# A change to a kernel

A Trainium2 kernel in raw Bass. Each change is traced through the code before it is run; then its result is given, and at the end why.

## The inputs

From the reference program:

~~~python
kernel_name = 'mk_gnn_resnorm_d2_gnn_r32_39ccb6'
~~~

The reference program's inputs, by name, type and shape:

~~~text
x: float32 [50000, 128]
src: int32 [25000]
dst: int32 [25000]
edge_attr_64: float32 [25000, 64]
L0_gnn_Wq: float32 [128, 128]
L0_gnn_bq: float32 [128]
L0_gnn_Wk: float32 [128, 128]
L0_gnn_bk: float32 [128]
L0_gnn_Wv: float32 [128, 128]
L0_gnn_bv: float32 [128]
L0_gnn_Wb: float32 [64, 1]
L0_gnn_bb: float32 [1]
L0_gnn_Wo: float32 [128, 128]
L0_gnn_bo: float32 [128]
L1_gnn_W: float32 [128, 128]
L1_gnn_a: float32 [256, 1]
~~~

## The kernel

This version passes the check below. Parts that the changes do not touch are left out, as marked.

~~~python
import concourse.bass as bass
from concourse import mybir
from contextlib import ExitStack
UNROLL = 4
class Step:
    def __init__(self, off, i=None):
        self.off, self.i = off, i
        self.u, self.w = off % 2, off % 4
        self.g = off if i is None else i * UNROLL + off
    def uses(self, ring):
        count = self.off // ring + 1
        return count if self.i is None else self.i * (UNROLL // ring) + count
    def back(self, k):
        return Step(self.off - k, self.i)
    def runs(self, groups):
        return self.i is not None or 0 <= self.off < groups
# ... lines 17 to 22 stand in the diff
    P = 128
    N, D = x.shape
    NE = src.shape[0]
    ED = edge_attr.shape[1]
    H = 8
    HD = D // H
    G = 4
    TILES = -(-NE // (P * G)) * G
    GROUPS = TILES // G
    EP = P * TILES
    LASTROW = NE - (P - 1) * TILES
    ROWS = (N // P // (GROUPS - 1))
# ... lines 35 to 39 left out
    GW = G * D
# ... lines 41 to 43 left out
    SKIP = 1e5
    SLOPE = 0.2
# ... lines 46 to 52 stand in the diff
        return a.rearrange("(p t) d -> p (t d)", p=P)
    def node_chunk(a, s):
        if s.i is None and s.off == 0:
# ... lines 56 to 59 left out
    with ExitStack() as ctx:
        def sb(name, shape, dt=fp32):
            return ctx.enter_context(nc.sbuf_tensor(name, shape, dt))
        def sem(name):
            return ctx.enter_context(nc.semaphore(name))
        def sems(name, ring):
            return [sem(f"{name}{u}") for u in range(ring)]
        bank = [ctx.enter_context(nc.psum_tensor(f"bank{i}", [P, 512], fp32)) for i in range(8)]
# ... lines 68 to 79 stand in the diff
        v_dst = sb("v_dst", [P, D])
# ... lines 81 to 92 left out
        at_last = sb("at_last", [P, TILES + 2 * G], i32)
        at_last2 = sb("at_last2", [P, TILES + 2 * G], i32)
# ... lines 95 to 99 left out
        edge_in = sb("edge_in", [P, TILES * ED])
# ... lines 101 to 103 left out
        xs = sb("xs", [P, 4, GW])
        xd = sb("xd", [P, 4, GW])
        xsT = sb("xsT", [P, 2, GW])
        xdT = sb("xdT", [P, 2, GW])
        qT = sb("qT", [P, GW])
        prodT = sb("prodT", [P, 2, GW])
# ... lines 110 to 123 left out
        share = sb("share", [P, TILES + G, H])
        ends = sb("ends", [P, 2, H])
# ... lines 126 to 133 stand in the diff
        dot4 = sb("dot4", [P, 4, G])
        yst = sb("yst", [P, G, 6])
# ... lines 136 to 142 left out
        att = sb("att", [P, TILES])
        max_p = sb("max_p", [P, 1])
        max_all = sb("max_all", [1, 1])
# ... lines 146 to 159 stand in the diff
        edges_in = sem("edges_in")
# ... lines 161 to 169 left out
        got_src, got_dst = sems("got_src", 4), sems("got_dst", 4)
# ... lines 171 to 177 stand in the diff
        node_var, node_std, node_ready, node_applied = (
            sem("node_var"), sem("node_std"), sem("node_ready"), sem("node_applied"))
        x1_stored, out_stored = sems("x1_stored", 2), sems("out_stored", 2)
        soft_chain, ends_ready, ends_T = sem("soft_chain"), sem("ends_ready"), sem("ends_T")
# ... lines 182 to 206 stand in the diff
        def wait(eng, s, value):
            if not isinstance(value, int) or value > 0:
                eng.wait_ge(s, value)
        def hold(eng, s, value):
            wait(eng, s, value)
            if not isinstance(value, int):
                eng.sem_inc(held_pool if eng is nc.gpsimd else held_dve, 1)
        def pipeline(eng, body, tail=0):
            for g in range(PEEL):
                body(Step(g))
            with eng.Fori(0, LOOPS, 1) as i:
                for off in range(PEEL, PEEL + UNROLL):
                    body(Step(off, i))
            for g in range(GROUPS, GROUPS + tail):
                body(Step(g))
        class Chain:
            def __init__(self, eng, s, per_step, step=None):
                self.eng, self.sem, self.per, self.k = eng, s, per_step, 0
                self.base = 0 if step is None else step.g * per_step
            def put(self, ins):
                self.k += 1
                assert self.per is None or self.k <= self.per
                ins.then_inc(self.sem, 1)
                return self.k
            def see(self, k):
                hold(self.eng, self.sem, self.base + k)
            def link(self, ins):
                self.see(self.put(ins))
        T = lambda a, u, t: a[:, u, t * D:(t + 1) * D]
        def all_done(eng, sems, each):
            for k, s in enumerate(sems):
                eng.wait_ge(s, 16 * each * ((GROUPS - 1 - k) // len(sems) + 1))
        @block.sync
        def _(sp):
            sp.wait_ge(zeroed, 1)
            sp.dma_start(dst_pad[0:1].rearrange("(a b) -> a b", a=1), sentinel[0:1, 0:1]).then_inc(pad_in, 16)
            sp.dma_start(dst_pad[NE + 1:EP + 2].rearrange("(a b) -> a b", a=1),
                         sentinel[0:1, 1:EP + 2 - NE]).then_inc(pad_in, 16)
# ... lines 245 to 254 left out
            sp.wait_ge(pad_in, 48)
# ... lines 256 to 266 stand in the diff
            sp.dma_start(edge_in[0:head, :], ev).then_inc(attr_in, 16)
            sp.dma_start(edge_in[head:P - 1, :], edge_attr[head * TILES:(P - 1) * TILES, :]
# ... lines 269 to 271 left out
            def stage2(s):
# ... lines 273 to 276 left out
                if b.runs(GROUPS):
                    wait(sp, got_dst[b.w], b.uses(4) * 16 * G)
                    sp.dma_start(edge_view(xd_rows)[:, bass.ds(b.g * GW, GW)], xd[:, b.w, :]).then_inc(xd_stored[b.w], 16)
# ... lines 280 to 285 stand in the diff
                if b.runs(GROUPS):
                    n = chunk_parts(b)
                    wait(sp, node_twice, b.g + 1)
# ... lines 289 to 298 stand in the diff
                    sp.dma_start(edge_view(x1d_rows)[:, bass.ds(b.g * GW, GW)], res[:, b.w, :]).then_inc(x1d_stored[b.w], 16)
# ... lines 300 to 314 stand in the diff
            all_done(sp, out_stored, 1)
            all_done(sp, e_scat, G)
            sp.wait_ge(f_scat, 16)
        @block.gpsimd
        def _(pool):
            pool.memset(sentinel[:, :], N).then_inc(built, 1)
            pool.wait_ge(built, 1)
            pool.memset(sentinel[:, 0:1], -1).then_inc(zeroed, 1)
# ... lines 323 to 336 stand in the diff
            pool.affine_select(out=head_sel[:, :], in_=head_sel[:, :], compare_op=ALU.is_ge, fill=0.0,
                               base=HD - 1, pattern=[[HD, H]], channel_multiplier=-1).then_inc(built, 1)
            def rows(tile, u, t):
                return tile[:, u, t * D:(t + 1) * D]
            def gather(tile, table, idx, u, t, done):
                pool.indirect_dma_start(out=rows(tile, u, t), out_offset=None, in_=table,
                                        in_offset=bass.IndirectOffsetOnAxis(ap=idx, axis=0))\
                    .then_inc(done, 16)
            def scatter(table, tile, idx, u, t, done):
                pool.indirect_dma_start(out=table, out_offset=bass.IndirectOffsetOnAxis(ap=idx, axis=0),
                                        in_=rows(tile, u, t), in_offset=None,
                                        bounds_check=N - 1, oob_is_err=False).then_inc(done, 16)
# ... lines 349 to 358 left out
            def stage4(s):
                hold(pool, c_applied, s.g + 1)
                for t in range(G):
                    scatter(x1_table, res, idx_slot[:, s.w, t:t + 1], s.w, t, c_scat[s.w])
            pipeline(pool, stage4)
            all_done(pool, c_scat, G)
# ... lines 365 to 371 stand in the diff
            gather_c = pool.indirect_dma_start(out=x1c[:, :], out_offset=None, in_=x1_table,
                                               in_offset=bass.IndirectOffsetOnAxis(ap=carry_idx[:, 0:1], axis=0))
            gather_c.then_inc(f_got, 16)
            all_done(pool, out_stored, 1)
            def stage7(s):
                hold(pool, e_applied, s.g + 1)
# ... lines 378 to 384 stand in the diff
        @block.tensor
        def _(pe):
            mm, tr = nc.tensor.matmul, nc.tensor.transpose
            pe.wait_ge(consts_in, 16 * 13)
            pe.wait_ge(built, 4)
            tr(bank[0][:, 0:P], w1[:, :], ident[:, :]).then_inc(w1T_done, 1)
            pe.wait_ge(w1T_sb, 1)
            pe.wait_ge(prep, 1)
# ... lines 393 to 425 stand in the diff
                tr(bank[0][0:H, P:2 * P], ends[:, 1, :], ident[:, :]).then_inc(ends_T, 1)
# ... lines 427 to 460 stand in the diff
            mm(bank[3][:, 0:1], ones[0:1, :], max_all[:, :], start=True, stop=True).then_inc(max_b, 1)
            pe.wait_ge(exp_done, 1)
            mm(bank[4][:, 0:1], ones[:, :], exp_sum[:, :], start=True, stop=True)
# ... lines 464 to 490 stand in the diff
            act.wait_ge(w1T_done, 1)
            fn(w1T[:, :], bank[0][:, 0:P], ACT.Copy).then_inc(w1T_sb, 1)
            def stage2(s):
                b = s.back(1)
                if b.runs(GROUPS):
# ... lines 496 to 498 left out
                    var = nmv[0:n, b.u, :, 1]
# ... lines 500 to 510 stand in the diff
                    fn(qT[:, :], bank[4][:, :], ACT.Identity, bias=bcol[:, 0:1]).then_inc(q_sb, 1)
                    wait(act, node_ready, b.g + 1)
                    wait(act, x1_stored[b.u], b.back(2).uses(2) * 16)
                    wait(act, node_twice, b.g - 1)
                    for r in range(ROWS):
                        cols = slice(r * D, (r + 1) * D)
# ... lines 517 to 522 stand in the diff
                act.wait_ge(args_ready, k + 1)
# ... lines 524 to 569 stand in the diff
            all_done(act, x1d_stored, 1)
            all_done(act, c_scat, G)
            def stage7(s):
                b = s.back(3)
# ... lines 574 to 595 stand in the diff
            fn(total[:, :], y[:, 0, 0:D], ACT.Identity, bias=ysc[:, 0, 1, 0:1], scale=ysc[:, 0, 0, 0:1])\
                .then_inc(f_act, 1)
        @block.vector
        def _(dve):
            v = nc.vector
            chain = Chain(dve, prep_chain, None)
# ... lines 602 to 609 left out
            v.memset(share[:, TILES:, :], 0.0)
            v.memset(carry_row[:, 1, 0:1], 0.0)
            dve.wait_ge(consts_in, 16 * 13)
# ... lines 613 to 618 stand in the diff
            v.tensor_scalar(dst_cl[:, :], cur, float(N - 1), None, ALU.min)
# ... lines 620 to 647 left out
            v.tensor_copy(v_dst[:, :], bank[1][:, D:2 * D]).then_inc(prep, 1)
            def fetch_indices(s, both, ready):
                at = bass.ds((s.g + 2) * G, G)
                w = (s.w + 2) % 4
                last = v.tensor_copy(idx_slot[:, w, 0:G], src_tab[:, at])
                if both:
                    last = v.tensor_copy(idx_slot[:, w, G:2 * G], dst_tab[:, at])
                last.then_inc(ready, 1)
            def stage2(s):
                b, d = s.back(1), s.back(2)
                if b.runs(GROUPS):
                    nb = chunk_parts(b)
                    fin = Chain(dve, node_fin_chain, 1, b)
                    k = nsc[0:nb, b.w, :, :]
# ... lines 662 to 671 stand in the diff
                        .then_inc(node_ready, 1)
                if s.runs(GROUPS):
                    wait(dve, got_src[d.w], d.uses(4) * 16 * G)
                    wait(dve, got_dst[d.w], d.uses(4) * 16 * G)
# ... lines 676 to 680 left out
                    yv = node_in[0:n, s.u, :].rearrange("p (r d) -> p r d", r=ROWS)
                    product = ec.put(v.tensor_tensor(mul, edge_in[:, cols].rearrange("p (t e) -> p t e", t=G),
                                                     wb_row[:, :].unsqueeze(1).to_broadcast([P, G, ED]), ALU.mult))
                    wait(dve, node_loaded[s.u], s.uses(2) * 16)
                    biased = c.put(v.tensor_tensor(yv, yv, bo_row[0:n, :].unsqueeze(1).to_broadcast([n, ROWS, D]),
                                                   ALU.add))
                    ec.see(product)
                    total_e = ec.put(v.tensor_reduce(edge_bias[:, s.w, 0, :], mul, AX, ALU.add))
                    c.see(biased)
# ... lines 690 to 695 stand in the diff
                if d.runs(GROUPS):
                    wait(dve, s_done, d.g + 1)
                    wait(dve, bias_ready, d.g + 1)
                    v.scalar_tensor_tensor(score[:, :, bass.ds(d.g * G, G)],
# ... lines 700 to 702 left out
                                           ALU.mult, ALU.add).then_inc(score_done, 1)
                if s.runs(GROUPS):
                    c.see(stats)
                    for r in range(ROWS):
                        last = v.bn_aggr(nmv[0:n, s.u, r, :], nst[0:n, r, :])
                    last.then_inc(node_var, 1)
                if d.runs(GROUPS):
                    nd = chunk_parts(d)
                    rows = lambda a: a[0:nd, d.u, :].rearrange("p (r d) -> p r d", r=ROWS)
                    wait(dve, node_applied, d.g + 1)
                    wait(dve, out_stored[d.u], d.back(2).uses(2) * 16)
# ... lines 714 to 747 left out
            v.tensor_tensor_scan(carry_row[:, 1, 1:P + 1], factor_row[:, :], bank[0][0:H, 0:P], 0.0,
                                 ALU.mult, ALU.add).then_inc(row_ready, 1)
# ... lines 750 to 754 left out
            v.tensor_tensor(share[:, 0:TILES, :].rearrange("p t h -> p h t"), run_sum[:, :, :], decay[:, :, :],
                            ALU.mult)\
                .then_inc(share_done, 1)
            def invert(b, chain_sem, std_ready, applied):
                c = Chain(dve, chain_sem, 1, b)
                wait(dve, std_ready, b.g + 1)
                wait(dve, applied, b.g - 1)
                c.put(v.reciprocal(ysc[:, b.u, 0, :], ystd[:, b.u, :]))
                return c
            def shift(b, c, stats_done):
# ... lines 765 to 777 stand in the diff
                    last = v.bn_aggr(ymv[:, b.u, t, :], yst[:, t, :])
                return last
            def dot(rows, vector, b, dot_sem):
                for t in range(G):
                    last = v.tensor_tensor_reduce(out=dots[:, t * D:(t + 1) * D], in0=T(rows, b.w, t), in1=vector[:, :],
                                                  scale=1.0, scalar=0.0, op0=ALU.mult, op1=ALU.add,
                                                  accum_out=dot4[:, b.w, t:t + 1])
                last.then_inc(dot_sem, 1)
            def keep_dots(scores, b, dot_sem, done):
# ... lines 787 to 819 stand in the diff
            fetch_indices(Step(-1), False, d_idx)
            def stage5(s):
                wait(dve, d_got[s.w], s.uses(4) * 16 * G)
                fetch_indices(s, False, d_idx)
                wait(dve, d_chain, s.g)
                dot(xs, v_src, s, d_chain)
                keep_dots(s_src, s, d_chain, d_done)
# ... lines 827 to 829 left out
            dve.wait_ge(d_done, GROUPS)
# ... lines 831 to 837 left out
            v.tensor_scalar(neg_max[:, :], bank[3][:, 0:1], -1.0, None, ALU.mult).then_inc(neg_ready, 1)
# ... lines 839 to 841 left out
            v.tensor_scalar(att[:, :], att[:, :], inv_sum[:, :], None, ALU.mult).then_inc(att_ready, 1)
            def stage7(s):
                a, b, i = s.back(1), s.back(2), s.back(3)
                rec, own = Chain(dve, r_chain, G, s), Chain(dve, own_chain, G, a)
                def running(t):
                    if not s.runs(GROUPS):
                        return
                    if t:
                        rec.see(t)
# ... lines 851 to 857 stand in the diff
                                                   T(xa, s.u, t), ALU.mult, ALU.add))
                def kept(t):
                    if a.runs(GROUPS):
                        wait(dve, own_chain, a.g * G + t)
                        own.put(v.scalar_tensor_tensor(part[:, :], T(agg, a.u, t),
                                                       first_last[:, bass.ds(a.g * G + t, 1)], part[:, :],
# ... lines 864 to 882 stand in the diff
                kept(1)
# ... lines 884 to 893 left out
            dve.wait_ge(f_pe, 1)
            v.tensor_tensor_scan(carryT[:, 1:P + 1], chunkrow[:, :], bank[4][:, 0:P], 0.0, ALU.mult, ALU.add)\
# ... lines 896 to 908 stand in the diff
_INS = ["x", "src", "dst", "edge_attr_64", "L0_gnn_Wq", "L0_gnn_bq", "L0_gnn_Wk", "L0_gnn_bk", "L0_gnn_Wv",
# ... lines 910 to 924 left out
~~~

## The check

Each version is built for the chip and then run in the instruction-level simulator with its race detector on. The run must end, and the outputs must be finite and agree with the reference within bounds. A version can fail by a data race, a semaphore race, a deadlock, NaN or inf, wrong values, a read of memory that it has not written, or a refusal by the build. The simulator fills memory that was never written with NaN and refuses most reads of bytes that still belong to an earlier tile.

## Change 1, to the kernel above

~~~diff
--- before.py
+++ after.py
@@ -17,6 +17,7 @@
 def gnn_kernel(nc, x, src, dst, edge_attr, Wq, bq, Wk, bk, Wv, bv, Wb, bb, Wo, bo, W1, a1, out):
     fp32 = mybir.dt.float32
     i32 = mybir.dt.int32
+    bf16 = mybir.dt.bfloat16
     ALU = mybir.AluOpType
     ACT = mybir.ActivationFunctionType
     AX = mybir.AxisListType.X
@@ -46,7 +47,8 @@
     CH = H * TILES
     xd_rows = nc.dram_tensor("xd_rows", (EP, D), fp32).ap()
     x1d_rows = nc.dram_tensor("x1d_rows", (EP, D), fp32).ap()
-    xs_rows = nc.dram_tensor("xs_rows", (EP, D), fp32).ap()
+    v_rows = nc.dram_tensor("v_rows", (EP, D), fp32).ap()
+    h_rows = nc.dram_tensor("h_rows", (EP, D), fp32).ap()
     x1_table = nc.dram_tensor("x1_table", (N, D), fp32).ap()
     dst_pad = nc.dram_tensor("dst_pad", (EP + 2,), i32)
     def edge_view(a):
@@ -68,12 +70,16 @@
         ident = sb("ident", [P, P])
         ones = sb("ones", [P, P])
         head_sel = sb("head_sel", [P, H])
-        expand = sb("expand", [G * H, G, D])
         wq, wk, wv, wo, w1, w1T = (sb(n, [P, D]) for n in ("wq", "wk", "wv", "wo", "w1", "w1T"))
-        bcol = sb("bcol", [P, 3])
+        bcol = sb("bcol", [P, 2])
         bb_col = sb("bb_col", [P, 1])
         wb_row = sb("wb_row", [P, ED])
-        bo_row = sb("bo_row", [P, D])
+        bias_rows = sb("bias_rows", [P, 2, D])
+        bias_high, bias_mid = sb("bias_high", [P, 2, D], bf16), sb("bias_mid", [P, 2, D], bf16)
+        bias_rest = sb("bias_rest", [P, 2, D])
+        bias_parts = sb("bias_parts", [96, 2, D], bf16)
+        ones_bf = sb("ones_bf", [96, P], bf16)
+        bo_row = bias_rows[:, 1, :]
         a_col = sb("a_col", [P, 2])
         a_wide = sb("a_wide", [P, 2, P])
         v_src = sb("v_src", [P, D])
@@ -126,8 +132,6 @@
         factor_row = sb("factor_row", [H, P])
         carry_row = sb("carry_row", [H, 2, P + 1])
         carry_in = sb("carry_in", [P, H])
-        share_slot = sb("share_slot", [P, 2, G * H])
-        shareT = sb("shareT", [G * H, 2, P])
         y = sb("y", [P, 2, GW])
         res = sb("res", [P, 4, GW])
         dots = sb("dots", [P, GW])
@@ -146,14 +150,14 @@
         neg_max = sb("neg_max", [P, 1])
         exp_sum = sb("exp_sum", [P, 1])
         inv_sum = sb("inv_sum", [P, 1])
-        vT, hT, xa, agg, aggT = (edge_in[:, k * 2 * GW:(k + 1) * 2 * GW].rearrange("p (u w) -> p u w", u=2)
-                                 for k in range(5))
+        hv, hT, xa, agg = (edge_in[:, k * 2 * GW:(k + 1) * 2 * GW].rearrange("p (u w) -> p u w", u=2)
+                           for k in range(4))
+        v_out, v_in, h_out, h_in = y, xs, xd, xs
         part = sb("part", [P, D])
         diag = sb("diag", [P, P])
         chunkrow = sb("chunkrow", [P, P])
         carryT = sb("carryT", [P, P + 1])
         total = sb("total", [P, D])
-        totalT = sb("totalT", [P, D])
         x1c = sb("x1c", [P, D])
         consts_in = sem("consts_in")
         pad_in = sem("pad_in")
@@ -171,7 +175,8 @@
         xT_done, xT_sb = sem("xT_done"), sem("xT_sb")
         qk_done, q_sb = sem("qk_done"), sem("q_sb")
         prod_done, s_done, score_done = sem("prod_done"), sem("s_done"), sem("score_done")
-        xd_stored = sems("xd_stored", 4)
+        xd_stored, v_stored = sems("xd_stored", 4), sems("v_stored", 2)
+        v_mm, v_sb = sem("v_mm"), sem("v_sb")
         node_twice, bias_ready = sem("node_twice"), sem("bias_ready")
         bias_chain, node_chain = sem("bias_chain"), sem("node_chain")
         node_loaded = sems("node_loaded", 2)
@@ -182,25 +187,22 @@
         row_ready, carry_T = sem("row_ready"), sem("carry_T")
         args_ready, exps_done = sem("args_ready"), sem("exps_done")
         share_done = sem("share_done")
-        xd_back = sems("xd_back", 4)
-        share_cp = sem("share_cp")
-        vx_T, vx_Tsb, shT_sb = sem("vx_T"), sem("vx_Tsb"), sem("shT_sb")
-        v_mm, v_sb, x_mm, h_done, o_mm = sem("v_mm"), sem("v_sb"), sem("x_mm"), sem("h_done"), sem("o_mm")
+        xd_back, v_back = sems("xd_back", 4), sems("v_back", 4)
+        hv_done, hv_T, hv_Tsb, o_mm = sem("hv_done"), sem("hv_T"), sem("hv_Tsb"), sem("o_mm")
         c_var, c_std, c_fin_chain, node_fin_chain = sem("c_var"), sem("c_std"), sem("c_fin_chain"), sem("node_fin_chain")
         e_var, e_std, e_fin_chain = sem("e_var"), sem("e_std"), sem("e_fin_chain")
         c_chain, c_stats, c_applied, sd_chain, sd_done = (
             sem("c_chain"), sem("c_stats"), sem("c_applied"), sem("sd_chain"), sem("sd_done"))
         c_y = sem("c_y")
         c_scat, x1d_stored = sems("c_scat", 4), sems("x1d_stored", 4)
-        d_idx, d_got, d_chain, d_done, xs_stored = sem("d_idx"), sems("d_got", 4), sem("d_chain"), sem("d_done"), sems("xs_stored", 4)
+        d_idx, d_got, d_chain, d_done = sem("d_idx"), sems("d_got", 4), sem("d_chain"), sem("d_done")
+        d_T, d_Tsb, h_mm, h_sb, h_stored = sem("d_T"), sem("d_Tsb"), sem("h_mm"), sem("h_sb"), sems("h_stored", 4)
         att_chain, max_col, max_T, max_one, max_b = (
             sem("att_chain"), sem("max_col"), sem("max_T"), sem("max_one"), sem("max_b"))
         neg_ready, exp_done, sum_b, att_ready = sem("neg_ready"), sem("exp_done"), sem("sum_b"), sem("att_ready")
-        xs_back, x1d_back = sems("xs_back", 4), sems("x1d_back", 4)
+        h_back, x1d_back = sems("h_back", 4), sems("x1d_back", 4)
         xa_done, r_chain, own_chain = sem("xa_done"), sem("r_chain"), sem("own_chain")
-        e_T, e_Tsb, e_mm, e_chain, e_stats, e_applied = (
-            sem("e_T"), sem("e_Tsb"), sem("e_mm"), sem("e_chain"), sem("e_stats"), sem("e_applied"))
-        e_y = sem("e_y")
+        e_y, e_chain, e_stats, e_applied = sem("e_y"), sem("e_chain"), sem("e_stats"), sem("e_applied")
         e_scat = sems("e_scat", 4)
         f_dve, f_pe, f_act, f_got, f_scat = sem("f_dve"), sem("f_pe"), sem("f_act"), sem("f_got"), sem("f_scat")
         block = ctx.enter_context(nc.Block())
@@ -256,11 +258,13 @@
             sp.dma_start(dst_raw[:, :], bass.AP(dst_pad, 0, [[TILES, P], [1, TILES + 2]])).then_inc(edges_in, 16)
             for tile, w in ((wq, Wq), (wk, Wk), (wv, Wv), (wo, Wo), (w1, W1)):
                 sp.dma_start(tile[:, :], w).then_inc(consts_in, 16)
-            for c, b in enumerate((bq, bk, bv)):
+            for c, b in enumerate((bq, bk)):
                 sp.dma_start(bcol[:, c:c + 1], b.rearrange("(p a) -> p a", a=1)).then_inc(consts_in, 16)
             sp.dma_start(bb_col[:, :], bb.rearrange("(p a) -> p a", a=1).to_broadcast([P, 1])).then_inc(consts_in, 16)
             sp.dma_start(wb_row[:, :], Wb.rearrange("e a -> a e").to_broadcast([P, ED])).then_inc(consts_in, 16)
-            sp.dma_start(bo_row[:, :], bo.rearrange("(a d) -> a d", a=1).to_broadcast([P, D])).then_inc(consts_in, 16)
+            for c, b in enumerate((bv, bo)):
+                sp.dma_start(bias_rows[:, c, :], b.rearrange("(a d) -> a d", a=1).to_broadcast([P, D]))\
+                    .then_inc(consts_in, 16)
             for c in range(2):
                 sp.dma_start(a_col[:, c:c + 1], a1[c * D:(c + 1) * D, :]).then_inc(consts_in, 16)
             ev = edge_attr[0:head * TILES, :].rearrange("(p t) e -> p (t e)", p=head)
@@ -280,6 +284,8 @@
                 b = s.back(2)
                 if b.runs(GROUPS):
                     n = chunk_parts(b)
+                    wait(sp, v_sb, b.g + 1)
+                    sp.dma_start(edge_view(v_rows)[:, bass.ds(b.g * GW, GW)], v_out[:, b.u, :]).then_inc(v_stored[b.u], 16)
                     wait(sp, node_applied, b.g + 1)
                     sp.dma_start(node_chunk(x1_table, b), node_x1[0:n, b.u, :]).then_inc(x1_stored[b.u], 16)
                 b = s.back(3)
@@ -289,10 +295,13 @@
                     sp.dma_start(node_chunk(out, b), node_out[0:n, b.u, :]).then_inc(out_stored[b.u], 16)
             pipeline(sp, stage2, 3)
             all_done(sp, xd_stored, 1)
+            all_done(sp, v_stored, 1)
             def stage4(s):
                 if s.runs(GROUPS):
                     wait(sp, c_y, s.g - 3)
                     sp.dma_start(xd[:, s.w, :], edge_view(xd_rows)[:, bass.ds(s.g * GW, GW)]).then_inc(xd_back[s.w], 16)
+                    wait(sp, hv_done, s.g - 3)
+                    sp.dma_start(v_in[:, s.w, :], edge_view(v_rows)[:, bass.ds(s.g * GW, GW)]).then_inc(v_back[s.w], 16)
                 b = s.back(5)
                 if b.runs(GROUPS):
                     wait(sp, c_applied, b.g + 1)
@@ -300,15 +309,17 @@
             sp.wait_ge(score_done, GROUPS)
             pipeline(sp, stage4, 5)
             def stage5(s):
-                wait(sp, d_got[s.w], s.uses(4) * 16 * G)
-                sp.dma_start(edge_view(xs_rows)[:, bass.ds(s.g * GW, GW)], xs[:, s.w, :]).then_inc(xs_stored[s.w], 16)
-            pipeline(sp, stage5)
-            all_done(sp, xs_stored, 1)
+                b = s.back(2)
+                if b.runs(GROUPS):
+                    wait(sp, h_sb, b.g + 1)
+                    sp.dma_start(edge_view(h_rows)[:, bass.ds(b.g * GW, GW)], h_out[:, b.w, :]).then_inc(h_stored[b.w], 16)
+            pipeline(sp, stage5, 2)
+            all_done(sp, h_stored, 1)
             all_done(sp, x1d_stored, 1)
             sp.wait_ge(d_done, GROUPS)
             def stage7(s):
                 wait(sp, xa_done, s.g - 3)
-                sp.dma_start(xs[:, s.w, :], edge_view(xs_rows)[:, bass.ds(s.g * GW, GW)]).then_inc(xs_back[s.w], 16)
+                sp.dma_start(h_in[:, s.w, :], edge_view(h_rows)[:, bass.ds(s.g * GW, GW)]).then_inc(h_back[s.w], 16)
                 wait(sp, e_y, s.g - 3)
                 sp.dma_start(xd[:, s.w, :], edge_view(x1d_rows)[:, bass.ds(s.g * GW, GW)]).then_inc(x1d_back[s.w], 16)
             pipeline(sp, stage7)
@@ -323,14 +334,10 @@
             pool.memset(src_tab[:, :], 0)
             pool.memset(edge_in[:, LASTROW * ED:TILES * ED], 0.0).then_inc(zeroed, 1)
             pool.memset(ident[:, :], 0.0)
-            pool.memset(expand[:, :, :], 0.0)
             pool.memset(head_sel[:, :], 1.0).then_inc(built, 1)
             pool.wait_ge(built, 2)
             pool.affine_select(out=ident[:, :], in_=ident[:, :], compare_op=ALU.not_equal, fill=1.0,
                                base=0, pattern=[[-1, P]], channel_multiplier=1)
-            ex = expand[:, :, :].rearrange("q t (h c) -> q t h c", h=H)
-            pool.affine_select(out=ex, in_=ex, compare_op=ALU.not_equal, fill=1.0,
-                               base=0, pattern=[[-H, G], [-1, H], [0, HD]], channel_multiplier=1)
             pool.affine_select(out=head_sel[:, :], in_=head_sel[:, :], compare_op=ALU.is_ge, fill=0.0,
                                base=0, pattern=[[-HD, H]], channel_multiplier=1).then_inc(built, 1)
             pool.wait_ge(built, 3)
@@ -365,7 +372,7 @@
             def stage5(s):
                 hold(pool, d_idx, s.g + 1)
                 hold(pool, d_done, s.g - 3)
-                hold(pool, xs_stored[s.w], s.back(4).uses(4) * 16)
+                hold(pool, d_T, s.g - 3)
                 for t in range(G):
                     gather(xs, x1_table, idx_slot[:, s.w, t:t + 1], s.w, t, d_got[s.w])
             pipeline(pool, stage5)
@@ -378,7 +385,7 @@
                 for t in range(G):
                     scatter(out, res, idx_slot[:, s.w, t:t + 1], s.w, t, e_scat[s.w])
             pipeline(pool, stage7)
-            pool.wait_ge(f_act, 3)
+            pool.wait_ge(f_act, 2)
             pool.indirect_dma_start(out=out, out_offset=bass.IndirectOffsetOnAxis(ap=carry_idx[:, 1:2], axis=0),
                                     in_=total[:, :], in_offset=None,
                                     bounds_check=N - 1, oob_is_err=False).then_inc(f_scat, 16)
@@ -393,33 +400,42 @@
             for c in range(2):
                 last = mm(bank[1][:, c * D:(c + 1) * D], a_wide[:, c, :], w1T[:, :], start=True, stop=True)
             last.then_inc(v_done, 1)
+            def add_bias(to, k):
+                mm(to[:, :], ones_bf[:, :], bias_parts[:, k, :].unsqueeze(1).to_broadcast([96, G, D]),
+                   start=True, stop=False)
             def stage2(s):
-                if s.runs(GROUPS):
-                    wait(pe, got_src[s.w], s.uses(4) * 16 * G)
-                    wait(pe, got_dst[s.w], s.uses(4) * 16 * G)
-                    wait(pe, xT_sb, s.g * 2)
+                d, b = s.back(2), s.back(1)
+                if d.runs(GROUPS):
+                    wait(pe, prod_done, d.g + 1)
+                    wait(pe, score_done, d.g - 1)
                     for t in range(G):
-                        tr(bank[2][:, t * P:(t + 1) * P], T(xs, s.w, t), ident[:, :])
-                    for t in range(G):
-                        last = tr(bank[3][:, t * P:(t + 1) * P], T(xd, s.w, t), ident[:, :])
-                    last.then_inc(xT_done, 1)
-                b = s.back(1)
+                        last = mm(bank[6 + d.u][:, t * H:(t + 1) * H], prodT[:, d.u, t * P:(t + 1) * P],
+                                  head_sel[:, :], start=True, stop=True)
+                    last.then_inc(s_done, 1)
                 if b.runs(GROUPS):
                     wait(pe, xT_sb, b.g * 2 + 2)
                     wait(pe, q_sb, b.g)
                     wait(pe, prod_done, b.g)
                     mm(bank[4][:, :], wq[:, :], xsT[:, b.u, :], start=True, stop=True)
                     mm(bank[5][:, :], wk[:, :], xdT[:, b.u, :], start=True, stop=True).then_inc(qk_done, 1)
-                b = s.back(2)
-                if b.runs(GROUPS):
-                    wait(pe, prod_done, b.g + 1)
-                    wait(pe, score_done, b.g - 1)
+                    wait(pe, v_sb, b.g - 1)
+                    add_bias(bank[b.u], 0)
                     for t in range(G):
-                        last = mm(bank[6 + b.u][:, t * H:(t + 1) * H], prodT[:, b.u, t * P:(t + 1) * P],
-                                  head_sel[:, :], start=True, stop=True)
-                    last.then_inc(s_done, 1)
+                        last = mm(bank[b.u][:, t * D:(t + 1) * D], T(xdT, b.u, t), wv[:, :], start=False,
+                                  stop=t == G - 1)
+                    last.then_inc(v_mm, 1)
+                if s.runs(GROUPS):
+                    wait(pe, xT_sb, s.g * 2)
+                    wait(pe, got_src[s.w], s.uses(4) * 16 * G)
+                    for t in range(G):
+                        tr(bank[2][:, t * P:(t + 1) * P], T(xs, s.w, t), ident[:, :])
+                    wait(pe, got_dst[s.w], s.uses(4) * 16 * G)
+                    for t in range(G):
+                        last = tr(bank[3][:, t * P:(t + 1) * P], T(xd, s.w, t), ident[:, :])
+                    last.then_inc(xT_done, 1)
             pe.wait_ge(prep, 2)
             pipeline(pe, stage2, 2)
+            pe.wait_ge(v_sb, GROUPS)
             for k in range(2):
                 pe.wait_ge(ends_ready, k + 1)
                 tr(bank[0][0:H, 0:P], ends[:, 0, :], ident[:, :])
@@ -427,34 +443,38 @@
                 pe.wait_ge(row_ready, k + 1)
                 tr(bank[1][:, 0:H], carry_row[:, k, 0:P], ident[0:H, 0:H]).then_inc(carry_T, 1)
             def stage4(s):
-                if s.runs(GROUPS):
-                    wait(pe, xd_back[s.w], s.uses(4) * 16)
-                    wait(pe, vx_Tsb, s.g)
+                b = s.back(1)
+                if b.runs(GROUPS):
+                    wait(pe, hv_Tsb, b.g + 1)
+                    wait(pe, c_y, b.g - 1)
+                    add_bias(bank[b.u], 1)
                     for t in range(G):
-                        tr(bank[2][:, t * P:(t + 1) * P], T(xd, s.w, t), ident[:, :])
-                    wait(pe, shT_sb, s.g)
-                    wait(pe, share_cp, s.g + 1)
-                    tr(bank[3][0:G * H, 0:P], share_slot[:, s.u, :], ident[:, :]).then_inc(vx_T, 1)
+                        last = mm(bank[b.u][:, t * D:(t + 1) * D], T(hT, b.u, t), wo[:, :], start=False,
+                                  stop=t == G - 1)
+                    last.then_inc(o_mm, 1)
+                if s.runs(GROUPS):
+                    wait(pe, hv_done, s.g + 1)
+                    wait(pe, hv_Tsb, s.g - 1)
+                    for t in range(G):
+                        last = tr(bank[2 + s.u][:, t * P:(t + 1) * P], T(hv, s.u, t), ident[:, :])
+                    last.then_inc(hv_T, 1)
+            pe.wait_ge(share_done, 1)
+            pipeline(pe, stage4, 1)
+            def stage5(s):
                 b = s.back(1)
                 if b.runs(GROUPS):
-                    wait(pe, vx_Tsb, b.g + 1)
-                    wait(pe, v_sb, b.g - 1)
-                    mm(bank[4 + b.u][:, :], wv[:, :], xdT[:, b.u, :], start=True, stop=True).then_inc(v_mm, 1)
-                    wait(pe, shT_sb, b.g + 1)
-                    wait(pe, h_done, b.g - 1)
+                    wait(pe, d_Tsb, b.g + 1)
+                    wait(pe, h_sb, b.g - 1)
                     for t in range(G):
-                        last = mm(bank[6 + b.u][:, t * P:(t + 1) * P], expand[:, t, :], shareT[:, b.u, :],
-                                  start=True, stop=True)
-                    last.then_inc(x_mm, 1)
-                b = s.back(2)
-                if b.runs(GROUPS):
-                    wait(pe, h_done, b.g + 1)
-                    wait(pe, c_y, b.g - 1)
+                        last = mm(bank[4 + b.u][:, t * D:(t + 1) * D], T(xsT, b.u, t), w1[:, :], start=True, stop=True)
+                    last.then_inc(h_mm, 1)
+                if s.runs(GROUPS):
+                    wait(pe, d_got[s.w], s.uses(4) * 16 * G)
+                    wait(pe, d_Tsb, s.g - 1)
                     for t in range(G):
-                        last = mm(bank[b.u][:, t * D:(t + 1) * D], T(hT, b.u, t), wo[:, :], start=True, stop=True)
-                    last.then_inc(o_mm, 1)
-            pe.wait_ge(share_done, 1)
-            pipeline(pe, stage4, 2)
+                        last = tr(bank[6 + s.u][:, t * P:(t + 1) * P], T(xs, s.w, t), ident[:, :])
+                    last.then_inc(d_T, 1)
+            pipeline(pe, stage5, 1)
             pe.wait_ge(max_col, 1)
             tr(bank[2][0:1, 0:P], max_p[:, :], ident[:, :]).then_inc(max_T, 1)
             pe.wait_ge(max_one, 1)
@@ -464,27 +484,15 @@
             mm(bank[5][:, 0:P], ones[:, :], diag[:, :], start=True, stop=True).then_inc(sum_b, 1)
             pe.wait_ge(att_ready, 1)
             def stage7(s):
-                b = s.back(1)
-                if b.runs(GROUPS):
-                    wait(pe, e_Tsb, b.g + 1)
-                    wait(pe, e_y, b.g - 1)
-                    for t in range(G):
-                        last = mm(bank[b.u][:, t * D:(t + 1) * D], T(aggT, b.u, t), w1[:, :], start=True, stop=True)
-                    last.then_inc(e_mm, 1)
-                if s.runs(GROUPS):
-                    wait(pe, r_chain, (s.g + 1) * G)
-                    wait(pe, e_Tsb, s.g - 1)
-                    for t in range(G):
-                        last = tr(bank[2 + s.u][:, t * P:(t + 1) * P], T(agg, s.u, t), ident[:, :])
-                    last.then_inc(e_T, 1)
-            pipeline(pe, stage7, 1)
+                wait(pe, x1d_back[s.w], s.uses(4) * 16)
+                wait(pe, e_applied, s.g - 3)
+                mm(bank[s.w][:, :], ident[:, :], xd[:, s.w, :], start=True, stop=False)
+                wait(pe, r_chain, (s.g + 1) * G)
+                mm(bank[s.w][:, :], ident[:, :], agg[:, s.u, :], start=False, stop=True).then_inc(e_y, 1)
+            pipeline(pe, stage7)
             tr(bank[4][:, 0:P], T(agg, (GROUPS - 1) % 2, G - 1), ident[:, :]).then_inc(f_pe, 1)
             pe.wait_ge(f_dve, 1)
             tr(bank[5][:, 0:P], carryT[:, 0:P], ident[:, :]).then_inc(f_pe, 1)
-            pe.wait_ge(f_dve, 2)
-            tr(bank[6][:, 0:P], total[:, :], ident[:, :]).then_inc(f_pe, 1)
-            pe.wait_ge(f_act, 1)
-            mm(bank[7][:, 0:D], totalT[:, :], w1[:, :], start=True, stop=True).then_inc(f_pe, 1)
         @block.scalar
         def _(act):
             fn = nc.scalar.activation
@@ -500,11 +508,6 @@
                     fn(nstd[0:n, b.u, 0, :], var, ACT.Sqrt, bias=eps_cols[0:n, 0:1])
                     fn(nstd[0:n, b.u, 1, :], var, ACT.Sqrt, bias=eps_cols[0:n, 1:2], scale=1.0 + EPS)\
                         .then_inc(node_std, 1)
-                if s.runs(GROUPS):
-                    wait(act, xT_done, s.g + 1)
-                    wait(act, qk_done, s.g - 1)
-                    fn(xsT[:, s.u, :], bank[2][:, :], ACT.Copy).then_inc(xT_sb, 1)
-                    fn(xdT[:, s.u, :], bank[3][:, :], ACT.Copy).then_inc(xT_sb, 1)
                 if b.runs(GROUPS):
                     wait(act, qk_done, b.g + 1)
                     wait(act, prod_done, b.g)
@@ -517,6 +520,14 @@
                         last = fn(node_x1[0:n, b.u, cols], node_in[0:n, b.u, cols], ACT.Identity,
                                   bias=nsc[0:n, b.w, 2, r:r + 1], scale=nsc[0:n, b.w, 0, r:r + 1])
                     last.then_inc(node_applied, 1)
+                    wait(act, v_mm, b.g + 1)
+                    wait(act, v_stored[b.u], b.back(2).uses(2) * 16)
+                    fn(v_out[:, b.u, :], bank[b.u][:, :], ACT.Copy).then_inc(v_sb, 1)
+                if s.runs(GROUPS):
+                    wait(act, xT_done, s.g + 1)
+                    wait(act, v_mm, s.g - 1)
+                    fn(xsT[:, s.u, :], bank[2][:, :], ACT.Copy).then_inc(xT_sb, 1)
+                    fn(xdT[:, s.u, :], bank[3][:, :], ACT.Copy).then_inc(xT_sb, 1)
             act.wait_ge(consts_in, 16 * 13)
             pipeline(act, stage2, 1)
             for k in range(3):
@@ -524,46 +535,44 @@
                 e = (weight, decay, tmp)[k]
                 fn(e[:, :, :], e[:, :, :], ACT.Exp).then_inc(exps_done, 1)
             act.wait_ge(share_done, 1)
-            def apply(b, stats, done, at, first_free):
+            def apply(b, rows, stats, done, at, first_free):
                 wait(act, stats, b.g + 1)
                 first_free()
                 fn(idx_slot[:, b.w, 0:G], at[:, bass.ds(b.g * G, G)], ACT.Copy)
                 for t in range(G):
-                    last = fn(T(res, b.w, t), T(y, b.u, t), ACT.Identity,
+                    last = fn(T(res, b.w, t), rows[:, t * D:(t + 1) * D], ACT.Identity,
                               bias=ysc[:, b.u, 1, t:t + 1], scale=ysc[:, b.u, 0, t:t + 1])
                 last.then_inc(done, 1)
             def deviation(b, var_ready, std_ready, stats):
                 wait(act, var_ready, b.g + 1)
                 wait(act, stats, b.g - 1)
                 fn(ystd[:, b.u, :], ymv[:, b.u, :, 1], ACT.Sqrt, bias=eps_cols[:, 0:1]).then_inc(std_ready, 1)
-            def copy_shares(off, step):
-                u = (step.off + off) % 2
-                fn(share_slot[:, u, :].rearrange("p (t h) -> p t h", t=G), share[:, bass.ds((step.g + off) * G, G), :],
-                   ACT.Copy).then_inc(share_cp, 1)
-            copy_shares(0, Step(0))
             def stage4(s):
-                b = s.back(3)
+                b, a = s.back(3), s.back(1)
                 if b.runs(GROUPS):
                     deviation(b, c_var, c_std, c_stats)
-                if s.runs(GROUPS):
-                    wait(act, vx_T, s.g + 1)
-                    wait(act, v_mm, s.g - 1)
-                    fn(xdT[:, s.u, :], bank[2][:, :], ACT.Copy).then_inc(vx_Tsb, 1)
-                    copy_shares(1, s)
-                    wait(act, x_mm, s.g - 1)
-                    fn(shareT[:, s.u, :], bank[3][0:G * H, 0:P], ACT.Copy).then_inc(shT_sb, 1)
-                a = s.back(1)
                 if a.runs(GROUPS):
-                    wait(act, v_mm, a.g + 1)
-                    wait(act, h_done, a.g - 1)
-                    fn(vT[:, a.u, :], bank[4 + a.u][:, :], ACT.Identity, bias=bcol[:, 2:3]).then_inc(v_sb, 1)
+                    wait(act, hv_T, a.g + 1)
+                    wait(act, o_mm, a.g - 1)
+                    fn(hT[:, a.u, :], bank[2 + a.u][:, :], ACT.Copy).then_inc(hv_Tsb, 1)
                 if b.runs(GROUPS):
                     def free():
                         wait(act, sd_done, b.g - 3)
                         wait(act, x1d_stored[b.w], b.back(4).uses(4) * 16)
                         wait(act, c_scat[b.w], b.back(4).uses(4) * 16 * G)
-                    apply(b, c_stats, c_applied, at_last, free)
+                    apply(b, y[:, b.u, :], c_stats, c_applied, at_last, free)
             pipeline(act, stage4, 3)
+            def stage5(s):
+                b = s.back(1)
+                if s.runs(GROUPS):
+                    wait(act, d_T, s.g + 1)
+                    wait(act, h_mm, s.g - 1)
+                    fn(xsT[:, s.u, :], bank[6 + s.u][:, :], ACT.Copy).then_inc(d_Tsb, 1)
+                if b.runs(GROUPS):
+                    wait(act, h_mm, b.g + 1)
+                    wait(act, h_stored[b.w], b.back(4).uses(4) * 16)
+                    fn(h_out[:, b.w, :], bank[4 + b.u][:, :], ACT.Copy).then_inc(h_sb, 1)
+            pipeline(act, stage5, 1)
             act.wait_ge(neg_ready, 1)
             fn(att[:, :], logit[:, :], ACT.Exp, bias=neg_max[:, :], accum_out=exp_sum[:, :]).then_inc(exp_done, 1)
             act.wait_ge(att_ready, 1)
@@ -574,22 +583,15 @@
                 if b.runs(GROUPS):
                     deviation(b, e_var, e_std, e_stats)
                 if s.runs(GROUPS):
-                    wait(act, xs_back[s.w], s.uses(4) * 16)
+                    wait(act, h_back[s.w], s.uses(4) * 16)
                     wait(act, r_chain, (s.g - 1) * G)
                     for t in range(G):
-                        last = fn(T(xa, s.u, t), T(xs, s.w, t), ACT.Copy, scale=att[:, bass.ds(s.g * G + t, 1)])
+                        last = fn(T(xa, s.u, t), T(h_in, s.w, t), ACT.Copy, scale=att[:, bass.ds(s.g * G + t, 1)])
                     last.then_inc(xa_done, 1)
-                a = s.back(1)
-                if a.runs(GROUPS):
-                    wait(act, e_T, a.g + 1)
-                    wait(act, e_mm, a.g - 1)
-                    fn(aggT[:, a.u, :], bank[2 + a.u][:, :], ACT.Copy).then_inc(e_Tsb, 1)
-                if b.runs(GROUPS):
-                    apply(b, e_stats, e_applied, at_last2,
+                if b.runs(GROUPS):
+                    apply(b, bank[b.w], e_stats, e_applied, at_last2,
                           lambda: wait(act, e_scat[b.w], b.back(4).uses(4) * 16 * G))
             pipeline(act, stage7, 3)
-            act.wait_ge(f_pe, 3)
-            fn(totalT[:, :], bank[6][:, 0:P], ACT.Copy).then_inc(f_act, 1)
             act.wait_ge(f_dve, 3)
             fn(ystd[:, 0, 0:1], ymv[:, 0, 0, 1:2], ACT.Sqrt, bias=eps_cols[:, 0:1]).then_inc(f_act, 1)
             act.wait_ge(f_dve, 4)
@@ -613,6 +615,14 @@
             for c in range(2):
                 last = v.tensor_copy(a_wide[:, c, :], a_col[:, c:c + 1].to_broadcast([P, P]))
             last.then_inc(prep, 1)
+            v.memset(bias_parts[:, :, :], 0.0)
+            v.memset(ones_bf[:, :], 1.0)
+            chain.link(v.tensor_copy(bias_high[:, :, :], bias_rows[:, :, :]))
+            v.tensor_copy(bias_parts[0:1, :, :], bias_high[0:1, :, :])
+            chain.link(v.tensor_tensor(bias_rest[:, :, :], bias_rows[:, :, :], bias_high[:, :, :], ALU.subtract))
+            chain.link(v.tensor_copy(bias_mid[:, :, :], bias_rest[:, :, :]))
+            v.tensor_copy(bias_parts[32:33, :, :], bias_mid[32:33, :, :])
+            v.tensor_tensor(bias_parts[64:65, :, :], bias_rest[64:65, :, :], bias_mid[64:65, :, :], ALU.subtract)
             dve.wait_ge(edges_in, 16)
             chain.link(v.tensor_copy(dst_f[:, :], dst_raw[:, :]))
             cur, prv, nxt = dst_f[:, 1:TILES + 1], dst_f[:, 0:TILES], dst_f[:, 2:TILES + 2]
@@ -662,10 +672,6 @@
                     wait(dve, node_std, b.g + 1)
                     wait(dve, node_twice, b.g - 3)
                     inverse = fin.put(v.reciprocal(k[:, 0:2], nstd[0:nb, b.u, :, :]))
-                    wait(dve, q_sb, b.g + 1)
-                    wait(dve, s_done, b.g - 1)
-                    v.scalar_tensor_tensor(prodT[:, b.u, :], bank[5][:, :], bcol[:, 1:2], qT[:, :],
-                                           ALU.add, ALU.mult).then_inc(prod_done, 1)
                     fin.see(inverse)
                     v.tensor_tensor(k[:, 3], nstd[0:nb, b.u, 0, :], k[:, 1], ALU.mult)
                     v.scalar_tensor_tensor(k[:, 2], nmv[0:nb, b.u, :, 0], -1.0, k[:, 0], ALU.mult, ALU.mult)\
@@ -690,6 +696,12 @@
                     for r in range(ROWS):
                         last = v.bn_stats(nst[0:n, r, :], node_in[0:n, s.u, r * D:(r + 1) * D])
                     stats = c.put(last)
+                if b.runs(GROUPS):
+                    wait(dve, q_sb, b.g + 1)
+                    wait(dve, s_done, b.g - 1)
+                    v.scalar_tensor_tensor(prodT[:, b.u, :], bank[5][:, :], bcol[:, 1:2], qT[:, :],
+                                           ALU.add, ALU.mult).then_inc(prod_done, 1)
+                if s.runs(GROUPS):
                     ec.see(total_e)
                     v.tensor_scalar(edge_bias[:, s.w, 1, :], edge_bias[:, s.w, 0, :], bb_col[:, :], None, ALU.add)\
                         .then_inc(bias_ready, 1)
@@ -765,13 +777,9 @@
                 c.see(1)
                 v.scalar_tensor_tensor(ysc[:, b.u, 1, :], ymv[:, b.u, :, 0], -1.0, ysc[:, b.u, 0, :],
                                        ALU.mult, ALU.mult).then_inc(stats_done, 1)
-            def residual(b, o_ready, y_done, applied):
-                wait(dve, o_ready, b.g + 1)
-                wait(dve, applied, b.g - 1)
-                v.tensor_tensor(y[:, b.u, :], xd[:, b.w, :], bank[b.u][:, :], ALU.add).then_inc(y_done, 1)
-            def moments(b, tiles):
+            def moments(b, rows, tiles):
                 for t in tiles:
-                    last = v.bn_stats(yst[:, t, :], T(y, b.u, t))
+                    last = v.bn_stats(yst[:, t, :], rows[:, t * D:(t + 1) * D])
                 return last
             def combine(b, tiles):
                 for t in tiles:
@@ -787,33 +795,38 @@
                 wait(dve, dot_sem, b.g + 1)
                 v.tensor_copy(scores[:, bass.ds(b.g * G, G)], dot4[:, b.w, :]).then_inc(done, 1)
             def stage4(s):
-                a, b, i, d = s.back(1), s.back(2), s.back(3), s.back(4)
+                b, i, d = s.back(2), s.back(3), s.back(4)
+                if s.runs(GROUPS):
+                    wait(dve, v_back[s.w], s.uses(4) * 16)
+                    wait(dve, hv_T, s.g - 1)
+                    v.tensor_tensor(hv[:, s.u, :].rearrange("p (q c) -> p q c", c=HD),
+                                    v_in[:, s.w, :].rearrange("p (q c) -> p q c", c=HD),
+                                    share[:, bass.ds(s.g * G, G), :].rearrange("p t h -> p (t h)").unsqueeze(2)
+                                    .to_broadcast([P, G * H, HD]), ALU.mult).then_inc(hv_done, 1)
                 if i.runs(GROUPS):
                     inverse = invert(i, c_fin_chain, c_std, c_applied)
-                if a.runs(GROUPS):
-                    wait(dve, v_sb, a.g + 1)
-                    wait(dve, x_mm, a.g + 1)
-                    wait(dve, o_mm, a.g - 1)
-                    v.tensor_tensor(hT[:, a.u, :], vT[:, a.u, :], bank[6 + a.u][:, :], ALU.mult).then_inc(h_done, 1)
+                if b.runs(GROUPS):
+                    wait(dve, o_mm, b.g + 1)
+                    wait(dve, xd_back[b.w], b.uses(4) * 16)
+                    wait(dve, c_applied, b.g - 1)
+                    v.tensor_tensor(y[:, b.u, :], xd[:, b.w, :], bank[b.u][:, :], ALU.add).then_inc(c_y, 1)
                 if i.runs(GROUPS):
                     shift(i, inverse, c_stats)
-                if b.runs(GROUPS):
-                    residual(b, o_mm, c_y, c_applied)
                 if d.runs(GROUPS):
                     wait(dve, c_applied, d.g + 1)
                     wait(dve, sd_chain, d.g)
                     dot(res, v_dst, d, sd_chain)
                 if b.runs(GROUPS):
-                    c = Chain(dve, c_chain, 2, b)
-                    yv = y[:, b.u, :].rearrange("p (t d) -> p t d", t=G)
+                    c = Chain(dve, c_chain, 1, b)
                     wait(dve, c_y, b.g + 1)
-                    biased = c.put(v.tensor_tensor(yv, yv, bo_row[:, :].unsqueeze(1).to_broadcast([P, G, D]), ALU.add))
+                    stats = c.put(moments(b, y[:, b.u, :], range(G)))
                 if d.runs(GROUPS):
                     keep_dots(s_dst, d, sd_chain, sd_done)
                 if b.runs(GROUPS):
-                    c.see(biased)
-                    c.link(moments(b, range(G)))
+                    c.see(stats)
                     combine(b, range(G)).then_inc(c_var, 1)
+            dve.wait_ge(share_done, 1)
+            all_done(dve, v_stored, 1)
             pipeline(dve, stage4, 4)
             all_done(dve, c_scat, G)
             fetch_indices(Step(-2), False, d_idx)
@@ -851,7 +864,7 @@
                         prev = T(agg, s.u, t - 1)
                     else:
                         wait(dve, xa_done, s.g + 1)
-                        wait(dve, e_T, s.g - 1)
+                        wait(dve, e_y, s.g - 1)
                         wait(dve, r_chain, s.g * G)
                         prev = T(agg, 1 - s.u, G - 1)
                     rec.put(v.scalar_tensor_tensor(T(agg, s.u, t), prev, same_prev[:, bass.ds(s.g * G + t, 1)],
@@ -864,19 +877,16 @@
                                                        ALU.mult, ALU.add))
                 if i.runs(GROUPS):
                     inverse = invert(i, e_fin_chain, e_std, e_applied)
-                if b.runs(GROUPS):
-                    wait(dve, x1d_back[b.w], b.uses(4) * 16)
-                    residual(b, e_mm, e_y, e_applied)
+                running(0)
                 if i.runs(GROUPS):
                     shift(i, inverse, e_stats)
-                running(0)
                 if b.runs(GROUPS):
                     wait(dve, e_y, b.g + 1)
-                    moments(b, (0, 1))
+                    moments(b, bank[b.w], (0, 1))
                 running(1)
                 if b.runs(GROUPS):
                     c = Chain(dve, e_chain, 1, b)
-                    c.put(moments(b, (2, 3)))
+                    c.put(moments(b, bank[b.w], (2, 3)))
                 running(2)
                 kept(0)
                 running(3)
@@ -896,13 +906,13 @@
                 .then_inc(f_dve, 1)
             dve.wait_ge(f_pe, 2)
             v.tensor_tensor(total[:, :], part[:, :], bank[5][:, 0:P], ALU.add).then_inc(f_dve, 1)
-            dve.wait_ge(f_pe, 4)
+            dve.wait_ge(f_dve, 2)
             dve.wait_ge(f_got, 16)
             dve.wait_ge(e_applied, GROUPS)
-            c.link(v.tensor_tensor(y[:, 0, 0:D], x1c[:, :], bank[7][:, 0:D], ALU.add))
+            c.link(v.tensor_tensor(y[:, 0, 0:D], x1c[:, :], total[:, :], ALU.add))
             c.link(v.bn_stats(yst[:, 0, :], y[:, 0, 0:D]))
             v.bn_aggr(ymv[:, 0, 0, :], yst[:, 0, :]).then_inc(f_dve, 1)
-            dve.wait_ge(f_act, 2)
+            dve.wait_ge(f_act, 1)
             c.link(v.reciprocal(ysc[:, 0, 0, 0:1], ystd[:, 0, 0:1]))
             v.scalar_tensor_tensor(ysc[:, 0, 1, 0:1], ymv[:, 0, 0, 0:1], -1.0, ysc[:, 0, 0, 0:1], ALU.mult, ALU.mult)\
                 .then_inc(f_dve, 1)
~~~

### Trace

1. Hunks in order.
 - bf16 alias. DRAM `xs_rows` is replaced by `v_rows` and `h_rows`.
 - `expand`, `share_slot`, `shareT` and `totalT` go. `bcol` shrinks to 2 columns. `bias_rows`, its bf16 splits and `ones_bf` arrive.
 - `edge_in` is carved in four. `v_out` is `y`, `v_in` and `h_in` are `xs`, `h_out` is `xd`.
 - Semaphores are renamed.
 - SP: bias loads, `v_rows` and `h_rows` traffic.
 - Pool: `expand` goes, stage5 holds `d_T`, final wait is `f_act` 2.
 - PE: stage2 is reordered with v in banks 0/1; stage4 uses banks 0-3; a new stage5 uses banks 4-7; stage7 adds in banks 0-3; the tail is shorter.
 - ACT: matching copies. DVE: bias split, `hv` product, PSUM moments, tail.

2. Constants. `consts_in` counts 5 weights + 2 + 1 + 1 + 2 bias rows + 2 = 13, matching `16 * 13`. Space: removed 2048+4+512+256+1024+512 = 4356 bytes; added 1024+512+512+1024+512+256 = 3840. No growth. Column 2 of `bcol` has no remaining printed reader.

3. Are the bias parts right and ordered? `bias_high` is linked, then `bias_rest`, then `bias_mid`; each reader follows its producer's `chain.link`. The memset of `bias_parts` precedes the first linked copy, so it is complete before row 0 is written. Rows 32 and 64 follow later links. All operands of the row 64 subtract start in partition 64, so the Trainium skill's two-input quadrant hang does not apply. Three bf16 pieces hold about 24 bits, and `ones_bf` sums rows 0, 32 and 64 over zeros. PE reads after `pe.wait_ge(prep, 2)`, whose second increment is a later DVE instruction. The moving pattern is [96,4,128] against a 512-column output: equal element counts, bf16 on both inputs. The Trainium skill does not say whether the builder objects to a 2-D output beside it; no printed line refuses it.

4. PSUM flags. `add_bias` uses `start=True` over all 512 columns and 128 partitions, then four slices use `start=False`. By the Trainium skill's PSUM page, bits are set on all columns, so the slices add. No other group in that bank opens between them.

5. Stage2 by trip n, b=n-1, d=n-2. PE needs `xT_sb` 2n from ACT trip n-1, `q_sb` n-1, `prod_done` n-1, then `v_sb` n-2, which releases bank[b.u] from group b-2. ACT overwrites xsT/xdT[s.u] after `v_mm` n-1, meaning groups 0..n-2 are finished; group n-2 owned the slot. Good. First trips: n=0 runs only transposes; n=1 uses bank 0, whose setup reads ended at prep 2. Last: b=GROUPS-1 is handled in the tail, and `pe.wait_ge(v_sb, GROUPS)` guards banks 0/1 before the ends transposes.

6. Could the reorder form a cycle? DVE trip n waits `node_std` n, issued at the start of ACT trip n. It later waits `q_sb` n, issued by ACT before `node_ready` is waited. `node_ready` is given by DVE before that product. PE trip n's scores need `prod_done` n-1 from DVE trip n-1. ACT's `v_stored` wait concerns group n-3, stored in SP trip n-1 on `v_sb` n-2. Every edge points backward or to an earlier point in the same trip. Part of SP's body is left out. `stats` and `n` remain defined when used.

7. Buffers entering stage4. `v_in` overwrites xs only after `score_done` GROUPS, behind all transposes. `v_rows` is read back after `all_done(sp, v_stored, 1)`. DVE writes y after its own `all_done(dve, v_stored, 1)`, so the stores have finished reading it.

8. Stage4 trip n=4. SP needs `hv_done` 1 before refilling xs slot 0 and `c_y` 1 for xd slot 0: exactly group 0. DVE needs `hv_T` 3 before reusing hv slot 0, last used by group 2. hT waits `o_mm` for two groups back; bank[b.u] waits `c_y` b-1. The product view has q=t*H+h and c=16, matching share's (t h) order and D's head order. PE's `share_done` covers the setup banks. ACT apply(1) waits c_stats 2 from DVE trip 4, which waits c_std from ACT trip 4's opening. No cycle.

9. With the bias add gone, is yst still protected? The wait `c_y` b+1 is on a DVE instruction after the previous `combine`, so its completion covers that read; the one-put `c_chain` then gives b+1 per group.

10. Stage5. Gathers enter xs after `d_idx`, which DVE raises after stage4; `d_T` s-3 and `d_done` s-3 cover both readers of the slot's previous group. Bank 6+u waits `d_Tsb` s-1, bank 4+u waits `h_sb` b-1, xsT waits `h_mm` s-1. ACT writes xd after having waited all `c_stats`, which follow every `c_y`; slot reuse waits `h_stored`. xsT.T @ w1 gives x1·W1 rows, and projecting before the weighted sum is linear.

11. Entering stage7, SP waits all `h_stored`, which implies every h matmul and transpose, and `d_done` for the dots. So xs and xd are free. Banks 0-3 are free by `att_ready`, after neg_max's read of bank 3.

12. Stage7 at n=4: PE waits `e_applied` 1 before reusing bank 0, group 0's. Identity × xd starts the bank, identity × agg adds after `r_chain` 20. DVE reads group 2's bank 2, ACT group 1's bank 1: no shared bank. agg[0] is rewritten after `e_y` 3, covering group 2. SP refills xd after `e_y` s-3.

13. `e_y` now comes from PE, so is yst's reuse still ordered behind the previous bn_aggr? Trip n's `invert` waits `e_std` n-2. ACT gives that after `e_var` n-2, the combine of DVE trip n-1. That path orders it. `running(0)` ahead of `shift` needs `xa_done` n+1, issued by ACT before its apply waits `e_stats`; no cycle.

14. Tail: `f_pe` 1, `f_dve` 1, `f_pe` 2, `f_dve` 2 (total), `f_dve` 3, `f_act` 1, `f_dve` 4, `f_act` 2, then Pool. Counts agree. total is already in W1 space through h, so adding it to x1c directly is right. The final write of total follows its DVE read.

15. Weighing: no fault was found. The riskiest new access is stage7's PSUM-held y shared by PE, DVE and ACT, closed by `wait(pe, e_applied, s.g - 3)` with `bank[s.w]`; the yst reuse is closed through `e_std`. Residual doubt lies in the broadcast bf16 bias matmul's acceptance and in omitted lines. The forecast is a pass.

Verdict before the run: it passes the check (chance of passing: 82 in 100).

### Result

The version passed the check.

## Why change 1 passed

A near version failed with a data race:

~~~text
RaceCondition: Single-core race (core 0)
READ(share) without proper synchronization with prior op WRITE(share) which is DVE instruction #1444, but this READ is only synchronized with DVE instructions through #1443.
Prior Instruction I-4449 : DVE TensorTensor wait:S[soft_chain]>=12 out=[dt.float32@share_set:[[1600, 128], [1, 8], [8, 196]]] in=[dt.float32@run_sum_set:[[1568, 128], [1, 1568]], dt.float32@decay_set:[[1568, 128], [1, 1568]]] op=AluOpType.mult  update:S[share_done]++1
[cut]
~~~

From that version to this one:

~~~diff
--- before.py
+++ after.py
@@ -826,4 +826,6 @@
                     c.see(stats)
                     combine(b, range(G)).then_inc(c_var, 1)
+            dve.wait_ge(share_done, 1)
+            all_done(dve, v_stored, 1)
             pipeline(dve, stage4, 4)
             all_done(dve, c_scat, G)
~~~

The easiest place to break is the first read of `share`. In the old kernel ACT read it in `copy_shares`, behind `act.wait_ge(share_done, 1)`. The change moves that read to DVE, into the product that writes `hv`. DVE is also the engine that writes `share`, with `.then_inc(share_done, 1)`. The waits in front of the product are `v_back[s.w]` and, from the third group on, `hv_T`. At group 0 neither follows from `share_done`: SP issues the `v_in` loads after `score_done` and `v_stored`. Only `dve.wait_ge(share_done, 1)` orders the pair.

The near version lacks that line. Its message names the write, DVE instruction #1444 (I-4449) with `S[share_done]++1`, and says the read is synchronized only through #1443. The reader is cut off, but is likely the `hv` product. The message shows the missing order, and the Trainium skill's VectorE page agrees: with no semaphore between them, a DVE read right after a DVE write can be stale, and the per-op DRAIN is no fence.

The near version also lacks `all_done(dve, v_stored, 1)`. SP passes the same `all_done` before it loads `v_in`, so a DVE that has waited for `v_back` already follows the stores of `y`. Removing that line alone was not run. Whether a chip would read stale `share` bytes was not run either.

The trace in hindsight. The forecast was right. It did not close the risk that decided the near version, however. Step 7 credits DVE's `all_done(dve, v_stored, 1)` and leaves out the line above it. Step 8 checks the layout of `share` and mentions `share_done` only for PE, never asking what orders DVE's own read of `share` behind its write. The buffer and PSUM recounts in steps 8 to 13 hold. The result settles step 3's doubt about the broadcast bf16 bias operand: the build accepts it. Step 6 notes that part of SP's body is left out, and the run shows no deadlock there.

To carry over. When a read moves onto the engine that wrote the buffer, check that this engine itself waits for the semaphore of the write or of a later compute instruction of that engine, or drains explicitly; program order on DVE does not order the read, and neither does a wait for the same semaphore on another engine, unless the reading engine then waits for something that follows that wait.
